# A change to a kernel

A Trainium2 kernel in raw Bass. Each change is traced through the code before it is run; then its result is given, and at the end why.

## The inputs

From the reference program:

~~~python
kernel_name = 'mk_prb_d1_jaxref_r4_3783dc'
_drawn_inputs = setup_inputs
def setup_inputs(seed: int=0):
    np.random.seed(seed)
    _w = jnp.asarray
    def _L0_attn_setup():
        import jax, jax.numpy as jnp
        import numpy as np
        DIM = 256
        H = 16
        HD = DIM // H
        BS = 64
        SPARSITY = 0.95
        SCALE = HD ** (-0.5)
        key = jax.random.key(seed)
        k1, k2, k3 = jax.random.split(key, 3)
        B, N = (2, 512)
        x = jax.random.normal(k1, (B, N, DIM), jnp.float32)
        qkv_w = jax.random.normal(k2, (3 * DIM, DIM), jnp.float32) * DIM ** (-0.5)
        proj_w = jax.random.normal(k3, (DIM, DIM), jnp.float32) * DIM ** (-0.5)
        proj_b = jnp.zeros((DIM,), jnp.float32)
        return {'x': x, 'qkv_w': qkv_w, 'proj_w': proj_w, 'proj_b': proj_b}
    _L0_attn_in = _L0_attn_setup()
    def _L0_ffn_setup():
        import jax, jax.numpy as jnp
        import numpy as np
        B, S, D = (2, 512, 256)
        E, K, F = (16, 2, 128)
        FS = 256
        key = jax.random.key(seed)
        ks = jax.random.split(key, 8)
        def w(k, shape, fan_in):
            return jax.random.normal(k, shape, jnp.float32) / np.sqrt(fan_in).astype(np.float32)
        return {'x': jax.random.normal(ks[0], (B, S, D), jnp.float32), 'Wr': w(ks[1], (D, E), D), 'Wg': w(ks[2], (E, D, F), D), 'Wu': w(ks[3], (E, D, F), D), 'Wd': w(ks[4], (E, F, D), F), 'Sg': w(ks[5], (D, FS), D), 'Su': w(ks[6], (D, FS), D), 'Sd': w(ks[7], (FS, D), FS)}
    _L0_ffn_in = _L0_ffn_setup()
    _d = {'L0_attn_x': _L0_attn_in['x'], 'L0_attn_qkv_w': _L0_attn_in['qkv_w'], 'L0_attn_proj_w': _L0_attn_in['proj_w'], 'L0_attn_proj_b': _L0_attn_in['proj_b'], 'L0_ffn_Wr': _L0_ffn_in['Wr'], 'L0_ffn_Wg': _L0_ffn_in['Wg'], 'L0_ffn_Wu': _L0_ffn_in['Wu'], 'L0_ffn_Wd': _L0_ffn_in['Wd'], 'L0_ffn_Sg': _L0_ffn_in['Sg'], 'L0_ffn_Su': _L0_ffn_in['Su'], 'L0_ffn_Sd': _L0_ffn_in['Sd']}
    _x0 = _d['L0_attn_x']
    _d['L0_attn_x'] = jax.random.normal(jax.random.fold_in(jax.random.key(seed), 1), (16, 512, 256), dtype=_x0.dtype)
    del _x0
    return _d
def setup_inputs(seed=0):
    import zlib
    import numpy as np
    out = dict(_drawn_inputs(seed))
    spreads = {'L0_attn_proj_b': (0.0, 0.1)}
    factors = {}
    for name, (base, spread) in spreads.items():
        noise = np.random.default_rng([zlib.crc32(name.encode()), seed]).standard_normal(out[name].shape)
        drawn = base * np.exp(spread * noise) if base else spread * noise
        out[name] = jnp.asarray(drawn.astype(out[name].dtype))
    for name, factor in factors.items():
        out[name] = (out[name] * factor).astype(out[name].dtype)
    return out
~~~

## The kernel

This version passes the check below. Parts that the changes do not touch are left out, as marked.

~~~python
from contextlib import ExitStack
import concourse.bass as bass
from concourse import mybir
ALU = mybir.AluOpType
ACT = mybir.ActivationFunctionType
AX = mybir.AxisListType.X
F32 = mybir.dt.float32
F32R = mybir.dt.float32r
I32 = mybir.dt.int32
P = 128
MASKED = -float(2 ** 100)
LN_EPS = 1e-5
class Order:
    def __init__(self, engine, sem, base=0):
        self.engine, self.sem, self.base, self.n = engine, sem, base, 0
# ... lines 16 to 20 left out
def f32(ap):
    return ap.bitcast(F32)
class Shapes:
    def __init__(self, x, qkv_wT, Wr, Wg, Sg):
        self.B, self.N, self.D = x.shape
        self.T = self.B * self.N
        self.KD = self.D // P
        self.TB = self.N // P
# ... lines 29 to 31 left out
        self.H, self.HD = 16, self.D // 16
        self.BS = 64
        self.M = self.N // self.BS
# ... lines 35 to 38 left out
def phase_route(nc, sh, dram, keep):
    B, N, D, KD, TB, NT, E = sh.B, sh.N, sh.D, sh.KD, sh.TB, sh.NT, sh.E
    ST, M = sh.SLOT_TILES, sh.M
    with ExitStack() as ctx:
        def sb(name, shape, dt=F32):
            return ctx.enter_context(nc.sbuf_tensor(name, shape, dt))
        def ps(name, shape=(P, 512)):
            return ctx.enter_context(nc.psum_tensor(name, list(shape), F32))
        def sem(name):
            return ctx.enter_context(nc.semaphore(name))
# ... lines 49 to 75 left out
        before = sb("before", [P, P])
# ... lines 77 to 109 left out
        def _(sp):
# ... lines 111 to 115 left out
            def step(b, i, load):
                ready, at, nxt = sp.snap(b + 1), sp.snap(b), sp.snap(b + 2)
# ... lines 118 to 129 left out
        def route_pairs(order):
# ... lines 131 to 152 left out
            v.tensor_tensor(r["pairs"][:].rearrange("p (e t) -> p t e", e=E), r["hot0"][:], r["hot1"][:],
                            ALU.add).then_inc(pairs_ready, 1)
# ... lines 155 to 169 left out
            do(v.scalar_tensor_tensor(out=r["base"][:], in0=r["begin"][:], scalar=float(P), in1=ahead[:, :, 0],
                                      op0=ALU.mult, op1=ALU.subtract))
# ... lines 172 to 181 left out
                do(v.tensor_reduce(r["slot"][:, j, :], r["cand"][:], AX, ALU.add))
            do(v.tensor_copy(keep["slot"][:], r["slot"][:]))
# ... lines 184 to 193 left out
            Q, G, W = ST // 2, sh.GATE_LAG, sh.DOWN_LAG
# ... lines 195 to 203 left out
        def _(pool):
# ... lines 205 to 220 left out
            nc.gpsimd.affine_select(out=keep["ident"][:], in_=keep["ident"][:], compare_op=ALU.not_equal, fill=1.0,
                                    base=0, pattern=[[-1, P]], channel_multiplier=1).then_inc(ident_made, 1)
            nc.gpsimd.affine_select(out=before[:], in_=before[:], compare_op=ALU.is_gt, fill=0.0,
                                    base=0, pattern=[[1, P]], channel_multiplier=-1).then_inc(ident_made, 1)
# ... lines 225 to 335 left out
                nc.tensor.matmul(ps_before[c][:], before[:], route["pairs"][:, cols], start=True, stop=True)
                last = nc.tensor.matmul(ps_all[c][:], ones[:], route["pairs"][:, cols], start=True, stop=True)
# ... lines 338 to 365 left out
def past(b, n):
    return not isinstance(b, int) or b >= n
# ... lines 368 to 381 left out
def phase_shared(nc, sh, dram, keep):
    B, N, D, KD, TB, NT, FS = sh.B, sh.N, sh.D, sh.KD, sh.TB, sh.NT, sh.FS
    M, BS, H, HD = sh.M, sh.BS, sh.H, sh.HD
    HG = P // HD
    KF = FS // P
    with ExitStack() as ctx:
        def sb(name, shape, dt=F32):
            return ctx.enter_context(nc.sbuf_tensor(name, shape, dt))
        def sem(name):
            return ctx.enter_context(nc.semaphore(name))
        def two(name, shape, dt=F32):
            return [sb(f"{name}{i}", shape, dt) for i in range(2)]
# ... lines 394 to 405 left out
        hh = [two(f"sh_hh{f}_", [P, N], F32R) for f in range(KF)]
        hl = [two(f"sh_hl{f}_", [P, N], F32R) for f in range(KF)]
        ps_gu = [[ctx.enter_context(nc.psum_tensor(f"sh_ps_gu{f}{g}", [P, N], F32)) for g in range(2)]
# ... lines 409 to 430 stand in the diff
        x_here = [sem(f"sh_x_here{i}") for i in range(2)]
# ... lines 432 to 449 left out
        def _(sp):
            for g, w in enumerate((dram["Sg"], dram["Su"])):
                sp.dma_start(w_in[:, :, g, :], w.rearrange("(k p) f -> p k f", p=P)).then_inc(w_here, 16)
            sp.dma_start(wd_in[:], dram["Sd"].rearrange("(k p) d -> p k d", p=P)).then_inc(w_here, 16)
            sp.dma_start(bias[:], dram["proj_b"].broadcast_to([P, D])).then_inc(w_here, 16)
            sp.dma_start(qkv_in[:], dram["qkv_wT"].rearrange("(k p) d -> p k d", p=P)[:, :, 0:2 * D]).then_inc(qkv_here, 16)
            for i in range(2):
                sp.dma_start(x_in[i][:], one(x_tok[i:i + 1])).then_inc(x_here[i], 16)
            def store_x(b, i):
                ready, at = (b + 1, b) if isinstance(b, int) else (sp.snap(b + 1), sp.snap(b))
                sp.wait_ge(xh_ready, ready)
                sp.wait_ge(xl_ready, ready)
# ... lines 462 to 472 stand in the diff
                sp.dma_start(one(part_tok[bass.ds(at, 1)]), part[i][:]).then_inc(part_stored[i], 16)
            def load(b, i):
                used, at = (b - 1, b) if isinstance(b, int) else (sp.snap(b - 1), sp.snap(b))
                sp.wait_ge(xb_ready, used)
                sp.dma_start(x_in[i][:], one(x_tok[bass.ds(at, 1)])).then_inc(x_here[i], 16)
# ... lines 478 to 482 left out
            with sp.Fori(2, B // 2) as h:
                for i in range(2):
# ... lines 485 to 512 stand in the diff
            def step(h, i):
                if past(h, 2):
                    pool.wait_ge(in_table[i], (h // 2 if isinstance(h, int) else h_half[0]) * (2 * G * 16))
                nc.gpsimd.tensor_copy(stage_place[i][:], keep["place"][:, :, bass.ds(h * G, G)]).then_inc(staged, 1)
                nc.gpsimd.tensor_copy(stage_token[i][:], keep["token"][:, bass.ds(h * G, G)]).then_inc(staged, 1)
# ... lines 518 to 532 left out
            for i in range(2):
                pool.wait_ge(in_table[i], (S // 2) * 2 * G * 16)
        @block.scalar
        def _(act):
            act.wait_ge(w_here, 64)
            nc.scalar.copy(w_part[0][:], w_in[:])
            nc.scalar.copy(wd_part[0][:], wd_in[:]).then_inc(w_high, 1)
            def high_x(b, i, before):
                if past(b, 2):
# ... lines 542 to 554 stand in the diff
                    act.wait_ge(gs_ready, KF * b - KF + f + 1)
                nc.scalar.activation(th[f][:], ps_gu[f][0][:], ACT.Tanh, scale=0.5).then_inc(tanh_ready, 1)
            def high_h(b, i, f):
# ... lines 558 to 560 left out
                nc.scalar.copy(hh[f][i][:], hid[f][:]).then_inc(hh_ready, 1)
            def step(b, hb, i):
                if not isinstance(b, int) or b < B - 1:
                    high_x(b + 1, 1 - i, hb + i)
                for f in range(KF):
# ... lines 566 to 573 stand in the diff
            with act.Fori(2, B // 2 - 1) as h:
                for i in range(2):
# ... lines 576 to 596 stand in the diff
                order = Order(dve, select_order)
                dve.wait_ge(c_in_psum, 1)
                order.done(nc.vector.tensor_reduce(c_top[:], ps_c[:], AX, ALU.max))
                order.wait()
                order.done(nc.vector.tensor_tensor(kept[:], ps_c[:], c_top[:].unsqueeze(2).broadcast_to([P, B, M]), ALU.is_ge))
# ... lines 602 to 608 stand in the diff
                    dve.wait_ge(gu_in_psum, KF * b - KF)
                    dve.wait_ge(x_stored[i], 32 * before)
                nc.vector.tensor_tensor(xl[i][:], keep["xT"][:, :, bass.ds(b * N, N)], f32(xh[i][:]),
                                        ALU.subtract).then_inc(xl_ready, 1)
            def hidden(b, f):
                dve.wait_ge(tanh_ready, KF * b + f + 1)
                nc.vector.scalar_tensor_tensor(out=gs[f][:], in0=th[f][:], scalar=1.0, in1=ps_gu[f][0][:],
                                               op0=ALU.add, op1=ALU.mult).then_inc(gs_ready, 1)
# ... lines 617 to 620 left out
                nc.vector.scalar_tensor_tensor(out=hid[f][:], in0=gs[f][:], scalar=0.5, in1=ps_gu[f][1][:],
                                               op0=ALU.mult, op1=ALU.mult).then_inc(hid_ready, 1)
# ... lines 623 to 625 left out
            def add_bias(b, hb, i):
                dve.wait_ge(x_here[i], 16 * hb + 16)
                nc.vector.tensor_tensor(xb[i][:], x_in[i][:], bias[:].unsqueeze(1).broadcast_to([P, TB, D]),
                                        ALU.add).then_inc(xb_ready, 1)
            def take_out(b, hb, i):
                if past(b, 2):
                    dve.wait_ge(part_stored[i], 16 * hb)
# ... lines 633 to 661 left out
        def _(pe):
# ... lines 663 to 669 left out
            def block_scores():
                pe.wait_ge(sums_ready, 1)
# ... lines 672 to 678 stand in the diff
            def gate_up(b, i):
# ... lines 680 to 708 left out
def phase_experts(nc, sh, dram, keep):
    D, KD, E, F, ST = sh.D, sh.KD, sh.E, sh.F, sh.SLOT_TILES
# ... lines 711 to 713 left out
    with ExitStack() as ctx:
        def sb(name, shape, dt=F32):
            return ctx.enter_context(nc.sbuf_tensor(f"ex_{name}", shape, dt))
        def ps(name, shape):
            return ctx.enter_context(nc.psum_tensor(f"ex_{name}", shape, F32))
        def sem(name):
            return ctx.enter_context(nc.semaphore(f"ex_{name}"))
# ... lines 721 to 757 left out
        def _(sp):
# ... lines 759 to 770 left out
            def step(p, i):
                i = i % 2
                at = p * (2 * P) if isinstance(p, int) else sp.snap(p * (2 * P))
                ready = p + 1 if isinstance(p, int) else sp.snap(p + 1)
# ... lines 775 to 795 left out
        def _(act):
# ... lines 797 to 824 left out
            half = [None]
# ... lines 826 to 874 left out
        def _(pe):
# ... lines 876 to 914 left out
            group = [None]
# ... lines 916 to 939 left out
def phase_attention(nc, sh, dram, keep):
    B, N, D, KD, TB, H, HD, M = sh.B, sh.N, sh.D, sh.KD, sh.TB, sh.H, sh.HD, sh.M
    G = 4
    Q = H // G
# ... lines 944 to 950 stand in the diff
    U = B * J
    WORK = ((1, "qk", 0), (2, "top", 0), (3, "qk", 1), (5, "o", 0), (7, "turn", 0), (9, "turn", 1), (10, "top", 1),
            (11, "qk", 2), (13, "o", 1), (15, "qk", 3), (17, "final", 0), (18, "top", 2), (19, "final", 1), (21, "o", 2),
            (23, "v", 0), (25, "v", 1), (26, "top", 3), (29, "o", 3))
    with ExitStack() as ctx:
        def sb(name, shape, dt=F32):
            return ctx.enter_context(nc.sbuf_tensor(f"at_{name}", shape, dt))
        def ps(name, shape):
            return ctx.enter_context(nc.psum_tensor(f"at_{name}", shape, F32))
        def sem(name):
            return ctx.enter_context(nc.semaphore(f"at_{name}"))
        ring = [ps(f"ring{i}", [P, 2, N]) for i in range(RING)]
        ps_pv = ps("ps_pv", [P, N])
        ps_work = ps("ps_work", [P, N])
        stack = [[sb(f"stack{s}{r}", [P, 4, N], F32R) for r in range(3)] for s in range(2)]
        pt = [sb(f"pt{t}", [P, G, N]) for t in range(TB)]
        w_part, wp_part = keep["qkv_part"], keep["proj_part"]
        vx = [sb(f"vx{i}", [P, TB, H, 2 * HD]) for i in range(3)]
        xh, xl = sb("xh", [P, KD, N], F32R), sb("xl", [P, KD, N], F32R)
# ... lines 970 to 976 stand in the diff
        on_raw = [sb(f"on_raw{c}", [P, N]) for c in range(KD)]
        on_part = [sb(f"on_part{x}", [P, KD, N], F32R) for x in range(2)]
        part = sb("part", [P, TB, D])
# ... lines 980 to 986 stand in the diff
            sem("qk_in_psum"), sem("raw_ready"), sem("split_high"), sem("split_ready"))
        qk_out = [sem(f"qk_out{g}") for g in range(KD)]
        stack_here = [sem(f"stack_here{g}") for g in range(KD)]
        s_in_psum, s_max = sem("s_in_psum"), sem("s_max")
        top_in_psum, top_high, top_low = sem("top_in_psum"), sem("top_high"), sem("top_low")
        top_here = [sem(f"top_here{i}") for i in range(2)]
# ... lines 993 to 996 left out
        on_in_psum, turn_ready, on_high, on_low = sem("on_in_psum"), sem("turn_ready"), sem("on_high"), sem("on_low")
# ... lines 998 to 1003 stand in the diff
        one = lambda ap: ap.rearrange("o p t d -> (o p) t d")
# ... lines 1005 to 1017 left out
        def at(j, first, last):
# ... lines 1019 to 1023 left out
        def group(c, q):
            return (2 * c + q // 2) % 3
        @block.sync
        def _(sp):
            def val(x):
                return x if isinstance(x, int) else sp.snap(x)
            def load_x(b):
                here, used = val(b), val(2 * b)
                if past(b, 1):
                    sp.wait_ge(v_in_psum, used)
# ... lines 1034 to 1081 stand in the diff
                sp.dma_start(one(out_tok[bass.ds(here, 1)]), part[:]).then_inc(out_stored, 16)
            def load_part(b):
                here, stored = val(b), val(16 * b)
                if past(b, 1):
# ... lines 1086 to 1126 stand in the diff
        @block.gpsimd
# ... lines 1128 to 1133 stand in the diff
            for i in range(3):
                nc.gpsimd.memset(vx[i][:], 0.0).then_inc(ones_made, 1)
            pool.wait_ge(ones_made, 4)
# ... lines 1137 to 1149 stand in the diff
                                        ALU.subtract).then_inc(split_ready, 1)
            def split_on(b, c):
# ... lines 1152 to 1157 stand in the diff
                                        ALU.subtract).then_inc(on_low, 1)
            def gather_y(b):
                if past(b, 1):
                    pool.wait_ge(added, 4 * b)
                nc.gpsimd.tensor_copy(stage[:], keep["slot"][:, :, bass.ds(TB * b, TB)]).then_inc(staged, 1)
                pool.wait_ge(staged, 1)
                pool.sem_clear(staged)
                for j in range(2):
                    for t in range(TB):
                        nc.gpsimd.indirect_dma_start(
                            out=yg[j][:, t, :], out_offset=None, in_=dram["y"],
                            in_offset=bass.IndirectOffsetOnAxis(ap=stage[:, j, t:t + 1], axis=0)).then_inc(y_here, 16)
            def add_y(b):
                pool.wait_ge(y_here, 2 * TB * 16 * (b + 1))
                for j in range(2):
                    nc.gpsimd.tensor_tensor(
                        yg[j][:], yg[j][:],
                        keep["weight"][:, j, bass.ds(TB * b, TB)].unsqueeze(2).broadcast_to([P, TB, D]),
                        ALU.mult).then_inc(added, 1)
                pool.wait_ge(part_here, 16 * b + 16)
# ... lines 1178 to 1187 stand in the diff
                    split_on(b - 1, 0)
                    split_on(b - 1, 1)
# ... lines 1190 to 1199 left out
        def _(act):
            def raw_qk(b, which):
                act.wait_ge(qk_in_psum, QK * b + which + 1)
                if past(b, 1) or which >= 2:
                    act.wait_ge(split_ready, QK * b + which - 1)
                nc.scalar.copy(qk_raw[which % 2][:], ps_work[:]).then_inc(raw_ready, 1)
            def take_v(b, c, o):
                act.wait_ge(v_in_psum, 2 * b + o + 1)
                nc.scalar.copy(vx[c][:, 2 * o:2 * o + 2, :, 0:HD],
                               ps_work[:].rearrange("p (t h d) -> p t h d", t=2, h=H)).then_inc(v_ready, 1)
            def raw_on(b, c):
# ... lines 1211 to 1213 left out
                nc.scalar.copy(on_raw[c][:], ps_work[:]).then_inc(turn_ready, 1)
            def take_pv(u):
# ... lines 1216 to 1218 left out
                nc.scalar.copy(o_unit[:], ps_pv[:]).then_inc(pv_ready, 1)
            def exp_pair(b, c, j):
                n, t, pair = J * b + j, j % HALF // 2, j % 2
                act.wait_ge(st_in_psum, n + 1)
                if pair == 0 and past(n, HALF):
# ... lines 1224 to 1230 stand in the diff
                take_v(0, 0, o)
            def body(b, c, first=False, last=False):
# ... lines 1233 to 1249 left out
        def _(dve):
            v = nc.vector
            def max_pair(b, slot, m, u, k):
# ... lines 1253 to 1257 left out
                v.tensor_reduce(cols[:, :, TB * pair + t], slot[0][:], AX, ALU.max).then_inc(s_max, 1)
            def take_top(u, q, past_use):
                i = q % 2
# ... lines 1261 to 1269 stand in the diff
                dve.wait_ge(ot_in_psum, u + 1)
                o = ps_work[:].rearrange("p (t g c) -> p t g c", t=TB, g=G)
                if past(u, 1):
                    dve.wait_ge(on_ready, u)
                v.reciprocal(rec[:], o[:, :, :, HD]).then_inc(rec_ready, 1)
# ... lines 1275 to 1277 left out
                v.tensor_tensor(on[:, :, q * G * HD:(q + 1) * G * HD].rearrange("p t (g d) -> p t g d", g=G),
                                o[:, :, :, 0:HD], rec[:].unsqueeze(3).broadcast_to([P, TB, G, HD]),
                                ALU.mult).then_inc(on_ready, 1)
            def add_final(b, o):
                dve.wait_ge(added, 4 * (b + 1))
                dve.wait_ge(fin_in_psum, 2 * b + o + 1)
                rows = part[:, 2 * o:2 * o + 2, :].rearrange("p t d -> p (t d)")
                v.tensor_tensor(rows, ps_work[:], rows, ALU.add).then_inc(fin_ready, 1)
# ... lines 1286 to 1289 left out
            def body(b, c, first=False, last=False):
                for j in range(J):
                    q = j // HALF
                    if not (last and q >= 2):
                        max_pair(b, (s_slot(c, j), q % 2), J * b + j + 2 * HALF, Q * b + q + 2, j % HALF)
# ... lines 1295 to 1301 stand in the diff
                            take_o(b - 1, Q - 1)
# ... lines 1303 to 1309 left out
        def _(pe):
            def qk(b, which):
# ... lines 1312 to 1340 left out
            def top_by_query(u, q):
                pe.wait_ge(s_max, HALF * u + HALF)
                nc.tensor.transpose(ps_work[0:G * TB, 0:P], top[q % 2][:], keep["ident"][:]).then_inc(top_in_psum, 1)
# ... lines 1344 to 1348 left out
            def work_free(b, name, which):
                if name == "qk":
                    pe.wait_ge(raw_ready, QK * (b + 1) + which + 1)
                elif name == "v":
                    pe.wait_ge(v_ready, 2 * (b + 1) + which + 1)
                elif name == "top":
                    pe.wait_ge(top_low, Q * b + which + 2)
                elif name == "o":
                    pe.wait_ge(on_ready, Q * b + which)
# ... lines 1358 to 1360 left out
                    pe.wait_ge(fin_ready, 2 * b + (which - 1))
# ... lines 1362 to 1368 stand in the diff
                    last = nc.tensor.matmul(slot[:, half, :], stack[0][r][rows, pl, t * P:(t + 1) * P],
                                            stack[1][r][rows, pl, :], start=True, stop=True)
                last.then_inc(s_in_psum, 1)
# ... lines 1372 to 1378 stand in the diff
                    last = nc.tensor.matmul(slot[:, half, :], stack[1][r][rows, pl, t * P:(t + 1) * P],
                                            stack[0][r][rows, pl, :], start=True, stop=True)
                last.then_inc(st_in_psum, 1)
            def pv(b, c, q, t):
# ... lines 1383 to 1389 left out
                for g in range(G):
# ... lines 1391 to 1397 stand in the diff
                qk(0, which)
            for o in range(2):
                pe.wait_ge(*((v_ready, 1) if o else (raw_ready, QK)))
# ... lines 1401 to 1408 left out
            def body(b, c, first=False, last=False):
                for j in range(J):
# ... lines 1411 to 1414 left out
                    else:
                        pe.wait_ge(s_max, n + 2 * HALF - 1)
# ... lines 1417 to 1427 left out
                    for name, which in at(j, first, last):
                        earlier = [w for k, *w in WORK if present(*w, first, last)]
                        here = earlier.index([name, which])
# ... lines 1431 to 1450 left out
            pe.wait_ge(on_ready, Q * B - 1)
            o_by_token(Q * B - 1)
            for c in range(KD):
                pe.wait_ge(*((turn_ready, KD * (B - 1) + 1) if c else (on_ready, Q * B)))
# ... lines 1455 to 1458 left out
def build(nc, x, qkv_wT, proj_wT, proj_b, Wr, Wg, Wu, Wd, Sg, Su, Sd, out, phases=9):
    sh = Shapes(x, qkv_wT, Wr, Wg, Sg)
    dram = dict(x=x, qkv_wT=qkv_wT, proj_wT=proj_wT, proj_b=proj_b, Wr=Wr, Wg=Wg, Wu=Wu, Wd=Wd, Sg=Sg, Su=Su,
                Sd=Sd, out=out)
    def scratch(name, shape, dt=F32):
        dram[name] = nc.dram_tensor(f"scratch_{name}", list(shape), dt, kind="Internal").ap()
# ... lines 1465 to 1476 stand in the diff
        keep = dict(
            ident=sb("ident", [P, P]),
            slot=sb("slot", [P, 2, sh.NT], I32),
# ... lines 1480 to 1485 stand in the diff
            keep["xT"] = inner.enter_context(nc.sbuf_tensor("xT_all", [P, sh.KD, sh.T], F32))
            keep["xsum"] = inner.enter_context(nc.sbuf_tensor("xsum", [P, sh.KD, sh.B * sh.M], F32))
            phase_route(nc, sh, dram, keep)
# ... lines 1489 to 1496 left out
def kernel(L0_attn_x, L0_attn_qkv_w, L0_attn_proj_w, L0_attn_proj_b, L0_ffn_Wr, L0_ffn_Wg, L0_ffn_Wu, L0_ffn_Wd,
           L0_ffn_Sg, L0_ffn_Su, L0_ffn_Sd):
# ... lines 1499 to 1505 stand in the diff
    nc = bacc.Bacc("TRN2", target_bir_lowering=False, num_devices=1)
    args = [nc.dram_tensor(n, a.shape, mybir.dt.from_np(a.dtype), kind="ExternalInput").ap()
# ... lines 1508 to 1511 left out
~~~

## The check

Each version is built for the chip and then run in the instruction-level simulator with its race detector on. The run must end, and the outputs must be finite and agree with the reference within bounds. A version can fail by a data race, a semaphore race, a deadlock, NaN or inf, wrong values, a read of memory that it has not written, or a refusal by the build. The simulator fills memory that was never written with NaN and refuses most reads of bytes that still belong to an earlier tile.

## Change 1, to the kernel above

~~~diff
--- before.py
+++ after.py
@@ -409,22 +409,20 @@
                  for f in range(KF)]
         ps_out = [ctx.enter_context(nc.psum_tensor(f"sh_ps_out{i}", [P, 2, D], F32)) for i in range(TB // 2)]
         qkv_in = sb("sh_qkv_in", [P, KD, 2 * D])
-        own_head = sb("sh_own_head", [P, HG])
+        own_all = sb("sh_own_all", [P, 2, 4, HD])
+        own_head = sb("sh_own_head", [P, 2, 4])
         eye_all = sb("sh_eye_all", [P, H, M])
         eye = sb("sh_eye", [P, M])
         k_sum = sb("sh_k_sum", [P, KD, B, M])
-        q_own = [sb(f"sh_q_own{g}", [P, B, HG, M]) for g in range(KD)]
+        q_own = [sb(f"sh_q_own{g}", [P, B, 2, M, 4]) for g in range(KD)]
         c_top = sb("sh_c_top", [P, B])
         kept = sb("sh_kept", [P, B, M])
         kept2 = sb("sh_kept2", [P, B, M])
-        mask = sb("sh_mask", [P, B, M])
-        wide = two("sh_wide", [P, M, BS])
         ps_sum = ctx.enter_context(nc.psum_tensor("sh_ps_sum", [P, 2, KD, B * M], F32))
         ps_c = ctx.enter_context(nc.psum_tensor("sh_ps_c", [P, B, M], F32))
         qkv_here, select_made, sums_in_psum = sem("sh_qkv_here"), sem("sh_select_made"), sem("sh_sums_in_psum")
+        own_made = sem("sh_own_made")
         sums_ready, c_in_psum, select_order = sem("sh_sums_ready"), sem("sh_c_in_psum"), sem("sh_select_order")
-        mask_ready, wide_ready = sem("sh_mask_ready"), sem("sh_wide_ready")
-        wide_stored = [sem(f"sh_wide_stored{i}") for i in range(2)]
         w_here = sem("sh_w_here")
         w_high = sem("sh_w_high")
         w_low = sem("sh_w_low")
@@ -462,11 +460,6 @@
                 for x, parts in enumerate((xh, xl)):
                     sp.dma_start(dram["xp"][bass.ds(at, 1), x].rearrange("o p k n -> (o p) k n"),
                                  f32(parts[i][:])).then_inc(x_stored[i], 16)
-            def store_wide(b, i):
-                ready, at = (b + 1, b) if isinstance(b, int) else (sp.snap(b + 1), sp.snap(b))
-                sp.wait_ge(wide_ready, ready)
-                sp.dma_start(dram["mask"][bass.ds(at, 1)].rearrange("o p n -> (o p) n"),
-                             wide[i][:].rearrange("p m c -> p (m c)")).then_inc(wide_stored[i], 16)
             def step(b, i):
                 ready, at = ((TB // 2) * (b + 1), b) if isinstance(b, int) else (sp.snap((b + 1) * (TB // 2)), sp.snap(b))
                 sp.wait_ge(part_ready, ready)
@@ -485,28 +478,22 @@
                     load(2 * h + i, i)
                     store_x(2 * h + i - 1, 1 - i)
                     step(2 * h + i - 2, i)
-                    store_wide(2 * h + i - 4, i)
             store_x(B - 1, 1)
             for b in range(B - 2, B):
                 step(b, b % 2)
-            for b in range(B - 4, B):
-                store_wide(b, b % 2)
             for i in range(2):
                 sp.wait_ge(part_stored[i], 16 * (B // 2))
                 sp.wait_ge(x_stored[i], 32 * (B // 2))
-                sp.wait_ge(wide_stored[i], 16 * (B // 2))
         @block.gpsimd
         def _(pool):
-            nc.gpsimd.memset(own_head[:], 1.0).then_inc(select_made, 1)
+            nc.gpsimd.memset(own_all[:], 1.0).then_inc(select_made, 1)
             nc.gpsimd.memset(eye_all[:], 1.0).then_inc(select_made, 1)
             pool.wait_ge(select_made, 2)
-            nc.gpsimd.affine_select(out=eye_all[:], in_=eye_all[:], compare_op=ALU.is_equal, fill=0.0, base=0,
-                                    pattern=[[-M, H], [-1, M]], channel_multiplier=1).then_inc(select_made, 1)
-            nc.gpsimd.affine_select(out=own_head[:], in_=own_head[:], compare_op=ALU.is_ge, fill=0.0, base=0,
-                                    pattern=[[-HD, HG]], channel_multiplier=1).then_inc(select_made, 1)
-            pool.wait_ge(select_made, 4)
-            nc.gpsimd.affine_select(out=own_head[:], in_=own_head[:], compare_op=ALU.is_gt, fill=0.0, base=HD,
-                                    pattern=[[HD, HG]], channel_multiplier=-1).then_inc(select_made, 1)
+            by_row = eye_all[:].rearrange("p (a r) m -> p a r m", r=4)
+            nc.gpsimd.affine_select(out=by_row, in_=by_row, compare_op=ALU.is_equal, fill=0.0, base=0,
+                                    pattern=[[-4 * M, H // 4], [-1, 4], [-4, M]], channel_multiplier=1).then_inc(select_made, 1)
+            nc.gpsimd.affine_select(out=own_all[:], in_=own_all[:], compare_op=ALU.is_equal, fill=0.0, base=0,
+                                    pattern=[[-4 * HD, 2], [-1, 4], [-4, HD]], channel_multiplier=1).then_inc(select_made, 1)
             G = 4
             stage_place = [sb(f"sh_stage_place{i}", [P, 2, G], I32) for i in range(2)]
             stage_token = [sb(f"sh_stage_token{i}", [P, G], I32) for i in range(2)]
@@ -542,13 +529,6 @@
                     act.wait_ge(gu_in_psum, KF * b - KF)
                     act.wait_ge(x_stored[i], 32 * before)
                 nc.scalar.copy(xh[i][:], keep["xT"][:, :, bass.ds(b * N, N)]).then_inc(xh_ready, 1)
-            def widen(b, hb, i):
-                if past(b, 2):
-                    act.wait_ge(wide_stored[i], 16 * hb)
-                else:
-                    act.wait_ge(mask_ready, 1)
-                nc.scalar.copy(wide[i][:], mask[:, bass.ds(b, 1), :].rearrange("p o m -> p (o m)").unsqueeze(2)
-                               .broadcast_to([P, M, BS])).then_inc(wide_ready, 1)
             def tanh(b, f):
                 act.wait_ge(gu_in_psum, KF * b + f + 1)
                 if past(b, 1):
@@ -566,8 +546,6 @@
                     tanh(b, f)
                 for f in range(KF):
                     high_h(b, i, f)
-                if past(b, 2):
-                    widen(b - 2, hb - 1, i)
             high_x(0, 0, 0)
             for b in range(4):
                 step(b, b // 2, b % 2)
@@ -576,21 +554,22 @@
                     step(2 * h + i, h, i)
             for b in range(B - 2, B):
                 step(b, b // 2, b % 2)
-            for b in range(B - 2, B):
-                widen(b, b // 2, b % 2)
         @block.vector
         def _(dve):
             dve.wait_ge(w_high, 1)
             nc.vector.tensor_tensor(w_part[1][:], w_in[:], f32(w_part[0][:]), ALU.subtract)
             nc.vector.tensor_tensor(wd_part[1][:], wd_in[:], f32(wd_part[0][:]), ALU.subtract).then_inc(w_low, 1)
             def block_means():
-                dve.wait_ge(select_made, 5)
+                dve.wait_ge(select_made, 4)
                 dve.wait_ge(sums_in_psum, 1)
                 nc.vector.tensor_copy(k_sum[:].rearrange("p k b m -> p k (b m)"), ps_sum[:, 1])
+                nc.vector.tensor_reduce(own_head[:], own_all[:], AX, ALU.max).then_inc(own_made, 1)
+                dve.wait_ge(own_made, 1)
                 for g in range(KD):
-                    last = nc.vector.tensor_tensor(
-                        q_own[g][:], ps_sum[:, 0, g].rearrange("p (b m) -> p b m", m=M).unsqueeze(2).broadcast_to([P, B, HG, M]),
-                        own_head[:].unsqueeze(1).unsqueeze(3).broadcast_to([P, B, HG, M]), ALU.mult)
+                    for e in range(2):
+                        last = nc.vector.tensor_tensor(
+                            q_own[g][:, :, e], ps_sum[:, 0, g].rearrange("p (b m) -> p b m", m=M).unsqueeze(3).broadcast_to([P, B, M, 4]),
+                            own_head[:, e].unsqueeze(1).unsqueeze(2).broadcast_to([P, B, M, 4]), ALU.mult)
                 last.then_inc(sums_ready, 1)
                 nc.vector.tensor_reduce(eye[:], eye_all[:].rearrange("p h m -> p m h"), AX, ALU.max)
             def select():
@@ -602,7 +581,7 @@
                 order.wait()
                 order.done(nc.vector.tensor_tensor(kept2[:], kept[:], eye[:].unsqueeze(1).broadcast_to([P, B, M]), ALU.max))
                 order.wait()
-                nc.vector.tensor_scalar(mask[:], kept2[:], -1.0, -MASKED, ALU.add, ALU.mult).then_inc(mask_ready, 1)
+                nc.vector.tensor_scalar(keep["mask"][:], kept2[:], -1.0, -MASKED, ALU.add, ALU.mult)
             def low_x(b, i, before):
                 dve.wait_ge(xh_ready, b + 1)
                 if past(b, 2):
@@ -672,7 +651,7 @@
                 for b in range(B):
                     for g in range(KD):
                         last = nc.tensor.matmul(ps_c[HG * M * g:HG * M * (g + 1), b, :],
-                                                q_own[g][:, b].rearrange("p h m -> p (h m)"), k_sum[:, g, b, :],
+                                                q_own[g][:, b].rearrange("p e m r -> p (e m r)"), k_sum[:, g, b, :],
                                                 start=True, stop=True)
                 last.then_inc(c_in_psum, 1)
             pe.wait_ge(w_low, 1)
@@ -944,7 +923,7 @@
     HALF = 2 * TB
     J = Q * HALF
     QK = 2 * KD
-    PAIRED, MASK0 = 2 * HD, 3 * HD
+    MASK0 = 3 * HD
     TOP0 = MASK0 + M
     ROWS = TOP0 + 2
     RING = 3
@@ -970,7 +949,7 @@
         qk_raw = [sb(f"qk_raw{s}", [P, N]) for s in range(2)]
         qk_part = [[sb(f"qk_part{s}{x}", [P, N], F32R) for x in range(2)] for s in range(2)]
         top = [sb(f"top{i}", [P, G * TB]) for i in range(2)]
-        top_part = [[sb(f"top_part{i}{x}", [G * TB, P], F32R) for x in range(2)] for i in range(2)]
+        top_part = [sb(f"top_part{i}", [G * TB, 2, P], F32R) for i in range(2)]
         o_unit = sb("o_unit", [P, N])
         rec = sb("rec", [P, TB, G])
         on = sb("on", [P, TB, D])
@@ -980,7 +959,9 @@
         yg = [sb(f"yg{j}", [P, TB, D]) for j in range(2)]
         stage = sb("stage", [P, 2, TB], I32)
         block_of = sb("block_of", [M, N])
-        minus = sb("minus", [2, N])
+        minus = sb("minus", [M, N])
+        zero = sb("zero", [M, N])
+        wide = sb("wide", [P, M, sh.BS])
         consts, ones_made, const_rows = sem("consts"), sem("ones_made"), sem("const_rows")
         x_here = sem("x_here")
         qk_in_psum, raw_ready, split_high, split_ready = (
@@ -998,6 +979,7 @@
         fin_in_psum, fin_ready = sem("fin_in_psum"), sem("fin_ready")
         staged, y_here, added = sem("staged"), sem("y_here"), sem("added")
         part_here, out_stored = sem("part_here"), sem("out_stored")
+        begun, widened, mask_out = sem("begun"), sem("widened"), sem("mask_out")
         tokens = lambda t: t.rearrange("(b t p) d -> b p t d", p=P, t=TB)
         part_tok = tokens(dram["part"])
         out_tok = dram["out"].rearrange("b (t p) d -> b p t d", p=P)
@@ -1034,48 +1016,43 @@
                 for x, into in enumerate((xh, xl)):
                     sp.dma_start(f32(into[:]), dram["xp"][bass.ds(here, 1), x].rearrange("o p k n -> (o p) k n")
                                  ).then_inc(x_here, 16)
-            def store_qk(b, which):
+            def slot(s, r, x):
+                return dram["stack"][s, r].rearrange("(e z) r n -> e (z r) n", e=2)[:, 4 * HD * x:4 * HD * (x + 1)]
+            def store_qk(b, c, which):
                 g, s = which // 2, which % 2
-                here, ready = val(b), val(QK * b + which + 1)
+                ready = val(QK * b + which + 1)
                 sp.wait_ge(split_ready, ready)
+                r = (2 * c + g) % 3
                 high, low = (f32(qk_part[s][x][:]) for x in range(2))
-                paired = lambda x: dram["qk"][bass.ds(here, 1), s, g, :, x, :].rearrange("o p n -> (o p) n")
-                sp.dma_start(paired(0), high).then_inc(qk_out[g], 16)
-                if s == 0:
-                    sp.dma_start(paired(1), low).then_inc(qk_out[g], 16)
-                else:
-                    sp.dma_start(paired(1), high).then_inc(qk_out[g], 16)
-                    sp.dma_start(dram["k_low"][bass.ds(here, 1), g].rearrange("o p n -> (o p) n"),
-                                 low).then_inc(qk_out[g], 16)
+                for x, rows in enumerate((high, high, low) if s else (high, low, high)):
+                    sp.dma_start(slot(s, r, x), rows).then_inc(qk_out[g], 16)
+            def store_mask(b, c):
+                ready = val(b + 1)
+                sp.wait_ge(widened, ready)
+                for g in range(KD):
+                    loaded = val(32 * b if g else 32 * b - 32)
+                    if past(b, 2 - g):
+                        sp.wait_ge(stack_here[1 - g], loaded)
+                    for e in range(2):
+                        rows = dram["stack"][1, (2 * c + g) % 3, 64 * e + MASK0:64 * e + TOP0].rearrange("m r n -> (m r) n")
+                        sp.dma_start(rows, wide[64 * g + 32 * e:64 * g + 32 * e + 32].rearrange("p m c -> p (m c)")
+                                     ).then_inc(mask_out, 16)
             def load_stack(b, c, g):
-                here, out = val(b), val(80 * b + 80)
+                out, masks = val(96 * b + 96), val(64 * b + 32 * g + 32)
                 if g == 1 and past(b, 1):
                     sp.wait_ge(st_in_psum, val(J * b - J // 2))
+                sp.wait_ge(mask_out, masks)
+                sp.wait_ge(qk_out[g], out)
                 r = (2 * c + g) % 3
-                for half in range(2):
-                    lo = 64 * half
-                    heads = dram["mask"][bass.ds(here, 1)].rearrange("o (r e m) n -> (o e) m r n", e=2, m=M)
-                    sp.dma_start(f32(stack[1][r][lo + MASK0:lo + TOP0, :, :]),
-                                 heads[half, :, 4 * g:4 * g + 4, :]).then_inc(stack_here[g], 16)
-                sp.wait_ge(qk_out[g], out)
-                for half in range(2):
-                    lo = 64 * half
-                    for s in range(2):
-                        both = dram["qk"][bass.ds(here, 1), s, g].rearrange("o (r e d) x n -> (o e) (d x) r n", e=2, d=HD)
-                        sp.dma_start(f32(stack[s][r][lo:lo + PAIRED, :, :]), both[half]).then_inc(stack_here[g], 16)
-                    third = dram["qk"][bass.ds(here, 1), 0, g, :, 0, :].rearrange("o (r e d) n -> (o e) d r n", e=2, d=HD)
-                    sp.dma_start(f32(stack[0][r][lo + PAIRED:lo + MASK0, :, :]), third[half]).then_inc(stack_here[g], 16)
-                    third = dram["k_low"][bass.ds(here, 1), g].rearrange("o (r e d) n -> (o e) d r n", e=2, d=HD)
-                    sp.dma_start(f32(stack[1][r][lo + PAIRED:lo + MASK0, :, :]), third[half]).then_inc(stack_here[g], 16)
+                for s in range(2):
+                    sp.dma_start(f32(stack[s][r][:]), dram["stack"][s, r]).then_inc(stack_here[g], 16)
             def top_rows(b, c, q):
                 ready = val(Q * b + q + 1)
                 sp.wait_ge(top_low, ready)
                 pairs = slice((q % 2) * 2, (q % 2) * 2 + 2)
-                for half in range(2):
-                    for x in range(2):
-                        row = 64 * half + TOP0 + x
-                        sp.dma_start(f32(stack[0][group(c, q)][row:row + 1, pairs, :]).rearrange("o r n -> o (r n)"),
-                                     f32(top_part[q % 2][x][half * HALF:(half + 1) * HALF, :])).then_inc(top_here[q % 2], 16)
+                for x in range(2):
+                    sp.dma_start(f32(stack[0][group(c, q)][TOP0 + x::64, pairs, :]).rearrange("e r n -> e (r n)"),
+                                 f32(top_part[q % 2][:, x, :])).then_inc(top_here[q % 2], 16)
             def store_out(b):
                 here, ready = val(b), val(2 * b + 2)
                 sp.wait_ge(fin_ready, ready)
@@ -1086,41 +1063,43 @@
                     sp.wait_ge(out_stored, stored)
                 sp.dma_start(part[:], one(part_tok[bass.ds(here, 1)])).then_inc(part_here, 16)
             load_x(0)
-            sp.wait_ge(consts, 4)
+            sp.wait_ge(consts, 5)
             for r in range(3):
-                for half in range(2):
-                    lo = 64 * half
-                    sp.dma_start(f32(stack[0][r][lo + MASK0:lo + TOP0, :, :]),
-                                 block_of[:].unsqueeze(1).broadcast_to([M, 4, N])).then_inc(const_rows, 16)
-                    sp.dma_start(f32(stack[1][r][lo + TOP0:lo + ROWS, :, :]),
-                                 minus[:].unsqueeze(1).broadcast_to([2, 4, N])).then_inc(const_rows, 16)
+                for e in range(2):
+                    for s, row, what in ((0, MASK0, block_of), (0, TOP0, zero), (1, TOP0, minus)):
+                        sp.dma_start(dram["stack"][s, r, 64 * e + row:64 * e + row + M],
+                                     what[:].unsqueeze(1).broadcast_to([M, 4, N])).then_inc(const_rows, 16)
+            store_mask(0, 0)
+            sp.wait_ge(const_rows, 16 * 18)
             for which in range(QK):
-                store_qk(0, which)
+                store_qk(0, 0, which)
                 if which % 2:
                     load_stack(0, 0, which // 2)
             load_part(0)
             top_rows(0, 0, 0)
             load_x(1)
             def body(b, c, first=False, last=False):
+                d = (c + 1) % 3
                 top_rows(b, c, 1)
                 if not last:
-                    store_qk(b + 1, 0)
-                    store_qk(b + 1, 1)
-                    load_stack(b + 1, (c + 1) % 3, 0)
+                    store_mask(b + 1, d)
+                    store_qk(b + 1, d, 0)
+                    store_qk(b + 1, d, 1)
+                    load_stack(b + 1, d, 0)
                 top_rows(b, c, 2)
                 if not last:
-                    store_qk(b + 1, 2)
-                    store_qk(b + 1, 3)
+                    store_qk(b + 1, d, 2)
+                    store_qk(b + 1, d, 3)
                 top_rows(b, c, 3)
                 if not last:
-                    load_stack(b + 1, (c + 1) % 3, 1)
+                    load_stack(b + 1, d, 1)
                 if not first:
                     store_out(b - 1)
                     load_part(b)
                 if not isinstance(b, int) or b + 2 < B:
                     load_x(b + 2)
                 if not last:
-                    top_rows(b + 1, (c + 1) % 3, 0)
+                    top_rows(b + 1, d, 0)
             batches(sp, body)
             store_out(B - 1)
             sp.wait_ge(out_stored, 16 * B)
@@ -1128,6 +1107,7 @@
         def _(pool):
             nc.gpsimd.memset(block_of[:], 1.0).then_inc(ones_made, 1)
             nc.gpsimd.memset(minus[:], -1.0).then_inc(consts, 1)
+            nc.gpsimd.memset(zero[:], 0.0).then_inc(consts, 1)
             pool.wait_ge(ones_made, 1)
             nc.gpsimd.affine_select(out=block_of[:], in_=block_of[:], compare_op=ALU.is_equal, fill=0.0, base=0,
                                     pattern=[[1, M], [0, sh.BS]], channel_multiplier=-1).then_inc(consts, 1)
@@ -1137,13 +1117,20 @@
             for i in range(3):
                 last = nc.gpsimd.memset(vx[i][:, :, :, HD:HD + 1], 1.0)
             last.then_inc(consts, 2)
+            def widen(b):
+                if past(b, 1):
+                    pool.wait_ge(mask_out, 64 * b)
+                    pool.sem_inc(begun, 1)
+                nc.gpsimd.tensor_copy(wide[:], keep["mask"][:, bass.ds(b, 1), :].rearrange("p o m -> p (o m)").unsqueeze(2)
+                                      .broadcast_to([P, M, sh.BS])).then_inc(widened, 1)
             def split(b, which):
                 s = which % 2
                 pool.wait_ge(raw_ready, QK * b + which + 1)
                 if which >= 2:
-                    pool.wait_ge(qk_out[0], 80 * b + 80)
+                    pool.wait_ge(qk_out[0], 96 * b + 96)
                 elif past(b, 1):
-                    pool.wait_ge(qk_out[1], 80 * b)
+                    pool.wait_ge(qk_out[1], 96 * b)
+                pool.sem_inc(begun, 1)
                 nc.gpsimd.tensor_copy(qk_part[s][0][:], qk_raw[s][:]).then_inc(split_high, 1)
                 pool.wait_ge(split_high, QK * b + which + 1)
                 nc.gpsimd.tensor_tensor(qk_part[s][1][:], qk_raw[s][:], f32(qk_part[s][0][:]),
@@ -1152,6 +1139,7 @@
                 pool.wait_ge(turn_ready, KD * b + c + 1)
                 if past(b, 1):
                     pool.wait_ge(fin_in_psum, 2 * b)
+                pool.sem_inc(begun, 1)
                 nc.gpsimd.tensor_copy(on_part[0][:, c, :], on_raw[c][:]).then_inc(on_high, 1)
                 pool.wait_ge(on_high, KD * b + c + 1)
                 nc.gpsimd.tensor_tensor(on_part[1][:, c, :], on_raw[c][:], f32(on_part[0][:, c, :]),
@@ -1178,10 +1166,12 @@
                 for j in range(2):
                     pool.wait_ge(added, 4 * b + 2 + j)
                     nc.gpsimd.tensor_tensor(part[:], part[:], yg[j][:], ALU.add).then_inc(added, 1)
+            widen(0)
             for which in range(QK):
                 split(0, which)
             def body(b, c, first=False, last=False):
                 if not last:
+                    widen(b + 1)
                     split(b + 1, 0)
                     split(b + 1, 1)
                 if not first:
@@ -1224,7 +1214,7 @@
                     act.wait_ge(pv_in_psum, (J // 2) * b + j // 2 - TB + 1)
                 nc.scalar.activation(pt[t][:, 2 * pair:2 * pair + 2, :], st_slot(c, j)[:], ACT.Exp,
                                      scale=float(HD) ** -0.5).then_inc(exp_ready, 1)
-            act.wait_ge(consts, 4)
+            act.wait_ge(consts, 5)
             for which in range(QK):
                 raw_qk(0, which)
             for o in range(2):
@@ -1261,9 +1251,9 @@
                 dve.wait_ge(top_in_psum, u + 1)
                 if past_use is not None:
                     dve.wait_ge(top_here[i], past_use)
-                v.tensor_copy(top_part[i][0][:], ps_work[0:G * TB, 0:P]).then_inc(top_high, 1)
+                v.tensor_copy(top_part[i][:, 0, :], ps_work[0:G * TB, 0:P]).then_inc(top_high, 1)
                 dve.wait_ge(top_high, u + 1)
-                v.tensor_tensor(top_part[i][1][:], ps_work[0:G * TB, 0:P], f32(top_part[i][0][:]),
+                v.tensor_tensor(top_part[i][:, 1, :], ps_work[0:G * TB, 0:P], f32(top_part[i][:, 0, :]),
                                 ALU.subtract).then_inc(top_low, 1)
             def take_o(b, q):
                 u = Q * b + q
@@ -1295,7 +1285,7 @@
                     for name, which in at(j, first, last):
                         if name == "top":
                             uses = 2 * b + (which + 1) // 2
-                            take_top(Q * b + which + 1, (which + 1) % Q, 64 * uses if past(b, 1) or which >= 1 else None)
+                            take_top(Q * b + which + 1, (which + 1) % Q, 32 * uses if past(b, 1) or which >= 1 else None)
                         elif name == "o" and which:
                             take_o(b, which - 1)
                         elif name == "o":
@@ -1362,7 +1352,7 @@
             def s_pair(slot, b, c, q, k):
                 t, pair = k // 2, k % 2
                 if k == 0 and q % 2 == 0:
-                    pe.wait_ge(stack_here[q // 2], 160 * b + 160)
+                    pe.wait_ge(stack_here[q // 2], 32 * b + 32)
                 r, pl = group(c, q), (q % 2) * 2 + pair
                 for half in range(2):
                     rows = slice(64 * half, 64 * half + TOP0)
@@ -1372,7 +1362,7 @@
             def st_pair(slot, b, c, j):
                 q, t, pair = j // HALF, j % HALF // 2, j % 2
                 if j % HALF == 0:
-                    pe.wait_ge(top_here[q % 2], 128 * b + 64 * (q // 2) + 64)
+                    pe.wait_ge(top_here[q % 2], 64 * b + 32 * (q // 2) + 32)
                 r, pl = group(c, q), (q % 2) * 2 + pair
                 for half in range(2):
                     rows = slice(64 * half, 64 * half + ROWS)
@@ -1391,7 +1381,6 @@
                     last = nc.tensor.matmul(ps_pv[2 * HD * g:2 * HD * (g + 1), :], vx[c][:, t, G * q + g, :],
                                             pt[t][:, g, :], start=(t == 0), stop=(t == TB - 1))
                 last.then_inc(pv_in_psum, 1)
-            pe.wait_ge(const_rows, 16 * 12)
             for which in range(QK):
                 if which:
                     pe.wait_ge(raw_ready, which)
@@ -1465,12 +1454,10 @@
     slots = sh.SLOT_TILES * P
     scratch("xn", [sh.T, sh.D])
     scratch("xp", [sh.B, 2, P, sh.KD, sh.N])
-    scratch("mask", [sh.B, P, sh.N])
     scratch("part", [sh.T, sh.D])
     scratch("table", [slots, 1], I32)
     scratch("y", [slots, sh.D])
-    scratch("qk", [sh.B, 2, sh.KD, P, 2, sh.N])
-    scratch("k_low", [sh.B, sh.KD, P, sh.N])
+    scratch("stack", [2, 3, P, 4, sh.N])
     with ExitStack() as ctx:
         def sb(name, shape, dt=F32):
             return ctx.enter_context(nc.sbuf_tensor(name, shape, dt))
@@ -1480,6 +1467,7 @@
             place=sb("place", [P, 2, sh.NT], I32),
             token=sb("token", [P, sh.NT], I32),
             weight=sb("weight", [P, 2, sh.NT]),
+            mask=sb("mask", [P, sh.B, sh.M]),
             experts=sb("experts", [1, sh.SLOT_TILES // 2 + sh.DOWN_LAG], I32),
         )
         with ExitStack() as inner:
@@ -1499,7 +1487,11 @@
     import numpy as np
     import concourse.bacc as bacc
     from concourse.bass_utils import run_bass_kernel_spmd
-    arrays = dict(x=L0_attn_x, qkv_wT=np.asarray(L0_attn_qkv_w).T, proj_wT=np.asarray(L0_attn_proj_w).T,
+    def by_half(w):
+        three, half, d = w.shape[0] // 3, 2, w.shape[1]
+        rows = w[:2 * three].reshape(-1, 4, half, 16, d).transpose(0, 2, 3, 1, 4).reshape(2 * three, d)
+        return np.concatenate([rows, w[2 * three:]])
+    arrays = dict(x=L0_attn_x, qkv_wT=by_half(np.asarray(L0_attn_qkv_w)).T, proj_wT=np.asarray(L0_attn_proj_w).T,
                   proj_b=np.asarray(L0_attn_proj_b).reshape(1, -1), Wr=L0_ffn_Wr, Wg=L0_ffn_Wg, Wu=L0_ffn_Wu,
                   Wd=L0_ffn_Wd, Sg=L0_ffn_Sg, Su=L0_ffn_Su, Sd=L0_ffn_Sd)
     arrays = {f"in_{n}": np.ascontiguousarray(a) for n, a in arrays.items()}
~~~

### Trace

1. The hunks in order.
- Shared buffers: `own_all [P,2,4,HD]`, `own_head [P,2,4]` and `q_own [P,B,2,M,4]` are new or reshaped. `mask`, `wide`, `mask_ready`, `wide_ready` and `wide_stored` go; `own_made` is new.
- Shared SP: `store_wide` and its waits go.
- Shared Pool: new selects for `eye_all` and `own_all`; `select_made` ends at 4.
- Shared ACT: `widen` goes.
- Shared DVE: head mask by reduce, `q_own` in `(e m r)` order, result in `keep["mask"]`.
- Shared PE: operand order `(e m r)`.
- Attention buffers: `top_part` merged; `minus`, `zero` and `wide` sized or added; semaphores `begun`, `widened`, `mask_out`.
- Attention SP: `slot`, `store_qk`, `store_mask` and `load_stack` go through DRAM `stack [2,3,P,4,N]`; `top_rows` writes both halves in one DMA per x; 18 constant DMAs.
- Attention Pool: `zero` memset, `widen`, the 96-based waits, `sem_inc(begun)`.
- ACT, DVE, PE: `consts` 5, top thresholds of 32, stack threshold of 32, `const_rows` wait moved to SP.
- Build and kernel: scratch tensors, `keep["mask"]`, `by_half`.

2. Does the weight permutation match the layout? `reshape(-1,4,half,16,d).transpose(0,2,3,1,4)` puts head 2r+e, element d at local row 64e+4d+r. The `own_all` select keeps p = 64e + r + 4d, which agrees. V rows are untouched.

3. Does the eye match? `q_own` flattened as `(e m r)` puts output partition 64g + 32e + 4m + r. `by_row` keeps p = 32a + r + 4m with a = 0..3. They agree, and the reduce over h collects them into [P, M].

4. Is `own_head` ready? Two memsets give 2, two selects give 4, and DVE waits for 4. The reduce increments `own_made`, and `dve.wait_ge(own_made, 1)` precedes its reader. Each multiply has one PSUM input, `ps_sum`, so it is legal. `sums_ready` sits on the last of four in-order multiplies.

5. Who orders `keep["mask"]`? It is written by the last `select` instruction, with no semaphore, and read in the attention phase by Pool. The phase closing is left out; the other `keep` tensors cross the same boundary. No printed line shows a gap.

6. Is every byte of DRAM `stack` written before its load? Per half, rows 0..47 come from three `slot` writes of 16 z rows (64 (z r) rows each). For s=0, 48..55 are `block_of` and 56..63 `zero`. For s=1, 48..55 are masks and 56..63 `minus`. The 3*2*3 = 18 constant DMAs match `16 * 18`. `consts` is 1+1+1+2 = 5. Source and destination of `slot` hold 128*512 elements each, in the order 64e+4d+r. All covered.

7. Does the load that covers top rows 56 and 57 collide with `top_rows`? `top_low` for (b,q) follows `s_max`, which follows S matmuls that waited `stack_here[q // 2] >= 32b+32`. So the load has landed. The destination `TOP0 + x::64` is partitions 56 and 120, stepped in dim 0; 2*1024 elements equal 16*128, with half outermost on both sides.

8. SBUF reuse. Slots are (2c+g)%3: b=0 uses 0,1; b=1 uses 2,0; b=2 uses 1,2. The g=0 load for b+1 overwrites the slot of b-1, g=1. It follows `top_rows(b, c, 1)`, whose PE transpose comes after all ST work of b-1, and matmuls complete in order. The g=1 load waits `J * b - J // 2`, which is 16 for b=1, the end of q=0,1 of batch 0. Both hold.

9. DRAM reuse. `store_mask(1)` with g=0 writes slot 2, first use. With g=1 it writes slot 0 and waits `stack_here[0] >= 32`. At b=2, g=0 writes slot 1 and waits `stack_here[1] >= 32`, the load of b=0; g=1 writes slot 2 and waits `stack_here[0] >= 64`. `store_qk` follows the same completed loads. No overwrite is early.

10. Counts on `qk_out[g]`: two values of `which`, three DMAs each, 6*16 = 96 per batch. `load_stack` and `split` wait for full multiples, after everything issued has been counted. Top: two DMAs per use give 32, two uses per batch per parity give 64. Sound.

11. Counts on `mask_out`. `store_mask` issues g=0,e=0; g=0,e=1; g=1,e=0; g=1,e=1, each `.then_inc(mask_out, 16)`, so 64 per batch. For b=0 neither `past(0,2)` nor `past(0,1)` holds, so all four go out with no wait between. Then `load_stack(0,0,0)` waits `masks = 0 + 0 + 32`. Can the two g=1 stores meet that 32? The Trainium skill's DMA page says HWDGE completion is not FIFO per issuing engine, and that two DMAs in flight on one semaphore can fill each other's count. Here four share it, and the threshold is half the total.

12. Does another wait close it? Between `store_mask(0, 0)` and the load stand `const_rows >= 288` (earlier, different DMAs), `split_ready` (Pool work unrelated to these stores) and `qk_out[0] >= 96` (the QK stores). None names the g=0 mask stores. Pool's `mask_out >= 64*b` first runs in `widen(1)`, and `split(0, ·)` precedes that. So nothing orders the g=0 mask stores before the read of `dram["stack"][1, 0]` rows 48..55 and 112..119.

13. Middle trip, b=5: the count stands at 320, full, because Pool's `widen(5)` required it. Four new stores go out; `stack_here` is already satisfied between them. `load_stack(5, ·, 0)` waits 352, again reachable by g=1 increments. The last batch, b=15, waits 992 of 1024 in the same way. The g=1 load waits for the full 64b+64 and is sound.

14. Other new waits. `widen(b)` waits for full 64b before overwriting `wide`. `begun` is only incremented and never waited on. `store_mask(b+1)` needs `widened >= b+2`, and Pool runs `widen(b+1)` first in its body, so there is no cycle. Attention SBUF gains about 4 KiB plus 512 bytes for the kept mask; the printed buffers reach about 180 KiB, well below 208.

15. Weighing. Layout, coverage, reuse and other counts hold. The one open place is the half-count wait on `mask_out`: the threshold 64b+32 can be met by different increments, first at batch 0. The QK stores take longer, so the values would probably be right, and the detector would name the ambiguous wait before wrong data appears. A data race on DRAM `stack` is the second reading of the same fault. A pass would need the detector to treat DMAs of one queue as completing in order. The forecast is a semaphore race.

Verdict before the run: it fails with a semaphore race (chance of passing: 17 in 100).

### Result

The version failed with a semaphore race.

~~~text
SemaphoreRace: SP (I-3240) waits for semaphore $220 at_mask_out >= 32, which can be met by SP (I-3226) (incremented it to 16), SP (I-3227) (incremented it to 32) and also by SP (I-3228) (incremented it to 48), SP (I-3229) (incremented it to 64): on hardware the wait may pass after either.
~~~

## Trying a fix

Steps 11 to 13 found it. `load_stack(0, 0, 0)` is I-3240, waiting for `at_mask_out >= 32`; I-3226 and I-3227 are the g=0 mask stores, I-3228 and I-3229 the g=1 ones. The repair must wait for all four, 64b+64.

~~~diff
--- before.py
+++ after.py
@@ -1039,5 +1039,5 @@
                                      ).then_inc(mask_out, 16)
             def load_stack(b, c, g):
-                out, masks = val(96 * b + 96), val(64 * b + 32 * g + 32)
+                out, masks = val(96 * b + 96), val(64 * b + 64)
                 if g == 1 and past(b, 1):
                     sp.wait_ge(st_in_psum, val(J * b - J // 2))
~~~

At 64b+64 every mask store issued so far is counted, so no increment is left to stand in for another. `store_mask` issues all four before the g=0 load, so the wait adds no cycle and no space. The remaining risk is a fault hidden behind this one, in the cross-phase use of `keep["mask"]` or the DRAM `stack` reuse. Both look ordered: the `stack_here` waits in `store_mask` cover the earlier loads. Chance of passing: 85 in 100.

The patched version passed the check.

The run confirms that waiting for the batch's full total removes the ambiguous wait; the patched version was not run on a chip. It cures the fault and adds more order than needed: the g=0 load now also waits for the two g=1 mask stores and gives up that overlap. One semaphore per g, mended at `store_mask`, `load_stack` and Pool's `widen`, would keep it. So waiting for all four is one repair, and not one that the fault forces.

## Why change 1 failed

For a wait for at least a count, an uncounted increment that can stand in for a counted one is safe only when it is ordered after the wait or after the increments that the wait counted. The Trainium skill's DMA page says that completion is not FIFO per issuing engine. Before the change, the masks were stored to DRAM in the shared phase, whose SP waited for full totals on `wide_stored[i]`, so `load_stack` needed no mask count.

A chip can be harmed. The following wait on `qk_out[0]` does not cover the mask stores by that page's rules. The QK destination's slowest dim is e, of size 2, so if the pattern is carried as written those stores use 2 engines. The 32-partition mask stores use 16, and data on the other engines stays unordered. The load could then take stale or unwritten mask rows (not run).

The trace in hindsight. Steps 11 and 12 decided it: a threshold of half the total, and no wait that names the g=0 stores. Step 13's 352, 992 and 1024 recount correctly.

Step 5 rests on a left-out phase boundary. Step 14's 180 KiB includes `keep` buffers whose shapes are not all printed. Step 15's "The QK stores take longer" is a guess about timing that no run shows.

The first result settles that the detector rejects the half-count wait even with the QK wait following it. The patched version leaves layout, slot reuse and top-row code unchanged, so its pass settles those doubts for the simulator.

To carry over. When several DMA stores are put on one semaphore and a load needs only the first ones, compare its threshold with everything that can be in flight on that semaphore. A partial total can be met by the later stores too.
